# A change to a kernel

A Trainium2 kernel in raw Bass. Each change is traced through the code before it is run; then its result is given, and at the end why.

## The inputs

The reference program's inputs, by name, type and shape:

~~~text
x: float32 [64, 64, 512]
itok_B_0_7: int32 [64]
itok_B_0_6: int32 [64]
L0_cond_weights: float32 [8, 64, 64]
L0_ffn_w_gate_up: float32 [4096, 512]
L0_ffn_w_proj: float32 [512, 2048]
L1_cond_W: float32 [512, 512]
L1_cond_A: float32 [8, 16, 512]
L1_cond_Bm: float32 [8, 512, 16]
L1_cond_scalings: float32 [8]
L1_ffn_router_w: float32 [4096, 512]
L1_ffn_router_b: float32 [4096]
L1_ffn_expert_w: float32 [8, 512, 512]
L1_ffn_expert_b: float32 [8, 512]
~~~

## The kernel

This version passes the check below. Parts that the changes do not touch are left out, as marked.

~~~python
from contextlib import ExitStack
import concourse.bass as bass
from concourse import mybir
F32 = mybir.dt.float32
F32R = mybir.dt.float32r
BF16 = mybir.dt.bfloat16
I32 = mybir.dt.int32
U16 = mybir.dt.uint16
ALU = mybir.AluOpType
ACT = mybir.ActivationFunctionType
AX = mybir.AxisListType
P = 128
D = 512
DC = D // P
NB_SAMPLES = 64
C = 64
T = NB_SAMPLES * C
BLK = 512
SUB = BLK // P
NBLK = T // BLK
SPB = BLK // C
HID = 4 * D
HC = HID // P
GROUP = 64
E = 8
RANK = 16
NT = T // P
PT = 8
KT = 12
KD = 2
EPS = 1.1920928955078125e-07
SCALE_FLOOR = 1.0011717677116394e-08
UW = 2 * D
UNITS = [u for j in range(HC) for u in ([("up", j), ("down", j // 2)] if j % 2 == 0 else [("up", j)])]
NU = len(UNITS)
def units_of(j):
    return [k for k, u in enumerate(UNITS) if u == ("up", j) or (j % 2 == 0 and u == ("down", j // 2))]
FRONT_AT = {1: ("t0",), 2: ("t1",), 3: ("xa",), 5: ("h0",), 7: ("h1",)}
def names_in_order(first):
    mix = ["mix0", "mix1"]
    if first:
        q = []
        for j in range(HC):
            q.append(f"gu{j}")
            if j + 2 < HC:
                q += [f"q{k}" for k in units_of(j + 2)]
        return ["q0", "q1", "q2"] + mix + q
    names = mix + ["ss"]
    for j in range(HC):
        names.append(f"gu{j}")
        names += FRONT_AT.get(j, ())
    return names
FIRST = names_in_order(True)
REST = names_in_order(False)
TAIL = ["ss", "t0", "t1", "xa", "h0", "h1"]
def use(i, name):
    if isinstance(i, int):
        if i == 0:
            n = FIRST.index(name)
        elif i == NBLK:
            n = len(FIRST) + (NBLK - 1) * len(REST) + TAIL.index(name)
        else:
            n = len(FIRST) + (i - 1) * len(REST) + REST.index(name)
        return n, n
    base = len(FIRST) - len(REST) + REST.index(name)
    return i * len(REST) + base, base
assert len(REST) % 2 == 0 and len(FIRST) % 2 == 0
def build(nc, x, idx7, idx6, cond_w, w_ffn, WcT, AT, Bt, scal, rwT, rb, ewT, eb, out):
    h_dram = nc.dram_tensor("h_scratch", (NT, P, DC, 2, P), F32, kind="Internal").ap()
    lead_dram = nc.dram_tensor("lead_scratch", (NT, P, D), F32, kind="Internal").ap()
    code_dram = nc.dram_tensor("code_scratch", (NT, P, 2 * D), BF16, kind="Internal").ap()
    x1_dram = nc.dram_tensor("x1_scratch", (T, D), F32, kind="Internal").ap()
    root = ExitStack()
    with root:
        def sb(name, shape, dt, ctx=root):
            return ctx.enter_context(nc.sbuf_tensor(name, shape, dt))
        def pb(name, shape, ctx=root, dt=F32):
            return ctx.enter_context(nc.psum_tensor(name, shape, dt))
        def sem(name):
            return root.enter_context(nc.semaphore(name))
        ident = sb("ident", [P, P], F32)
        pa = ExitStack()
        group_mean = sb("group_mean", [P, P], BF16, pa)
        wgu = sb("wgu", [P, DC, 2 * HID], F32R, pa)
        wpj = sb("wpj", [P, HC, D], F32R, pa)
        wc_hi = sb("wc_hi", [P, DC, D], F32R, pa)
        wc_lo = sb("wc_lo", [P, DC, D], F32R, pa)
        a_hi = sb("a_hi", [P, DC, P], F32R, pa)
        a_lo = sb("a_lo", [P, DC, P], F32R, pa)
        b_hi = sb("b_hi", [P, D], F32R, pa)
        b_lo = sb("b_lo", [P, D], F32R, pa)
        x_res = sb("x_res", [P, SUB, D], F32, pa)
        x_mix = sb("x_mix", [P, SUB, D], F32, pa)
        mixw = sb("mixw", [P, SUB, P], F32, pa)
        y_hi = sb("y_hi", [P, DC, BLK], F32R, pa)
        y_lo = sb("y_lo", [P, DC, BLK], F32R, pa)
        gate = sb("gate", [P, 2, BLK], F32, pa)
        hid = sb("hid", [P, 2, BLK], F32, pa)
        hid_hi = sb("hid_hi", [P, 2, BLK], F32R, pa)
        hid_lo = sb("hid_lo", [P, 2, BLK], F32R, pa)
        sq = sb("sq", [P, BLK], F32, pa)
# ... lines 102 to 107 left out
        idx_i = sb("idx_i", [P, NB_SAMPLES], I32, pa)
        adapter_i = sb("adapter_i", [P, 1], I32, pa)
        adapter_f = sb("adapter_f", [P, 1], F32, pa)
        scal_sb = sb("scal_sb", [P, 1], F32, pa)
        lmask = sb("lmask", [P, NB_SAMPLES], F32, pa)
        pq = ExitStack()
        q_raw = sb("q_raw", [P, 3, UW], F32, pq)
# ... lines 115 to 122 left out
        xa = sb("xa", [P, BLK], F32, pa)
# ... lines 124 to 126 left out
        slot = [pb(f"slot{s}", [P, 2, BLK], pa) for s in range(2)]
        pj = [pb(f"pj{s}", [P, D], pa) for s in range(SUB)]
# ... lines 129 to 137 left out
        HO = D // 2
# ... lines 139 to 151 left out
        L = sb("L", [P, 2, E, HO], F32, p2)
# ... lines 153 to 175 left out
        raw_small = sem("raw_small")
        small_in = sem("small_in")
        consts = sem("consts")
        dconst = sem("dconst")
        lm = sem("lm")
        ident_ready = sem("ident_ready")
        w_hi_ready = sem("w_hi_ready")
        w_lo_ready = sem("w_lo_ready")
        subject_in = sem("subject_in")
        xmix_in = sem("xmix_in")
        mixw_in = sem("mixw_in")
        xres_in = sem("xres_in")
        qraw_in = [sem(f"qraw_in{b}") for b in range(3)]
        filled = sem("filled")
        drained = sem("drained")
        act_half = sem("act_half")
        gate_ready = sem("gate_ready")
        hi_ready = sem("hi_ready")
        sq_ready = sem("sq_ready")
        lo_ready = sem("lo_ready")
        ss_ready = sem("ss_ready")
        proj_done = sem("proj_done")
# ... lines 198 to 202 left out
        h_stored = sem("h_stored")
        q_in = sem("q_in")
# ... lines 205 to 233 left out
        exp_step = sem("exp_step")
        out_done = [sem("out_done0"), sem("out_done1")]
        block = root.enter_context(nc.Block())
        A_USES = len(FIRST) + (NBLK - 1) * len(REST) + len(TAIL)
        def l1_use(l, name):
            return use(l + 1, name)
        def act_halves(i, k):
            if isinstance(i, int) and i == 0:
                return k
            return 2 + (i - 1) * 6 + k
# ... lines 244 to 247 left out
        XB = x.rearrange("(i s p) t -> i p s t", s=SUB, p=P)
        X1B = x1_dram.rearrange("(i s p) t -> i p s t", s=SUB, p=P)
        HB = h_dram.rearrange("(i s) p c v k -> i c v p s k", s=SUB)
        HT = h_dram.rearrange("n p c v k -> n p (c v k)")
        OT = out.rearrange("(n p) d -> n p d", p=P)
        X1T = x1_dram.rearrange("(n p) d -> n p d", p=P)
        RWT = rwT.rearrange("(c p) (e o) -> e p c o", p=P, o=D)
        EWT = ewT.rearrange("(c p) (e o) -> e p c o", p=P, o=D)
        def one(ap, i):
            if isinstance(i, int):
                return ap[i]
            names = " ".join("abcdef"[:len(ap.shape) - 1])
            return ap[bass.ds(i, 1)].rearrange(f"z {names} -> (z a) {names[2:]}"
                                               .replace("(z a)", "(z a)"))
        @block.sync
        def _(sp):
            def gather_mix(i):
                for q in range(SPB):
                    v = sp.value_load(subject_i[0:1, bass.ds(i * SPB + q, 1)], min_val=0, max_val=E - 1)
                    r = (q % 2) * C
                    sp.dma_start(mixw[r:r + C, q // 2, r:r + C],
                                 cond_w[bass.ds(v * C, C), :]).then_inc(mixw_in, 16)
            def load_h(n, u):
                sp.dma_start(hb[:, u, :, :, :].bitcast(F32).rearrange("p c v k -> p (c v k)"), one(HT, n)).then_inc(hb_in[u], 16)
            sp.dma_start(subject_i[:, :], idx7).then_inc(subject_in, 16)
            for k in range(NU):
                if k >= 3:
                    sp.wait_ge(q_in, 2 * (k - 2))
                sp.dma_start(q_raw[:, k % 3, :], w_ffn[k]).then_inc(qraw_in[k % 3], 16)
                if k == 2:
                    sp.dma_start(x_mix[:, :, :], one(XB, 0)).then_inc(xmix_in, 16)
                    sp.dma_start(hid[:, 0, :].rearrange("p (c n) -> p c n", c=DC),
                                 AT.rearrange("(c p) n -> p c n", p=P)).then_inc(raw_small, 16)
                    sp.dma_start(hid[:, 1, :], Bt).then_inc(raw_small, 16)
                    sp.dma_start(x_res[:, :, :], WcT.rearrange("(c p) n -> p c n", p=P)).then_inc(raw_small, 16)
                    sp.dma_start(idx_i[:, :], idx6).then_inc(small_in, 16)
                    sp.dma_start(scal_sb[:, :], scal).then_inc(small_in, 16)
                    sp.wait_ge(dconst, 1)
                    sp.wait_ge(subject_in, 16)
                    gather_mix(0)
            sp.wait_ge(w_lo_ready, 3)
            sp.dma_start(x_res[:, :, :], one(XB, 0)).then_inc(xres_in, 16)
            with sp.Fori(1, NBLK) as i:
                mixed = sp.snap(use(i - 1, "mix1")[0] + 1)
                sp.wait_ge(drained, mixed)
                sp.dma_start(x_mix[:, :, :], one(XB, i)).then_inc(xmix_in, 16)
                gather_mix(i)
            sp.wait_ge(drained, use(NBLK - 1, f"gu{HC - 1}")[0] + 1)
            sp.dma_start(bias_sb[:, :, :, :], rb).then_inc(braw_in, 16)
            for e in range(E):
                sp.dma_start(rraw[:, e, :, :], RWT[e]).then_inc(rraw_in[e], 16)
                if e == 3:
                    sp.wait_ge(filled, use(NBLK, "t1")[0] + 1)
                    sp.wait_ge(x1_stored, 16 * NBLK)
                    load_h(0, 0)
# ... lines 303 to 379 left out
        @block.scalar
        def _(act):
            def small_weights():
                act.wait_ge(raw_small, 48)
                nc.scalar.activation(wc_hi[:, :, :], x_res[:, :, :], ACT.Copy).then_inc(w_hi_ready, 1)
                nc.scalar.activation(a_hi[:, :, :], hid[:, 0, :].rearrange("p (c n) -> p c n", c=DC), ACT.Copy).then_inc(w_hi_ready, 1)
                nc.scalar.activation(b_hi[:, :], hid[:, 1, :], ACT.Copy).then_inc(w_hi_ready, 1)
            def mix(i):
                for u in range(2):
                    n, s = use(i, f"mix{u}")
                    act.wait_ge(filled, n + 1)
                    nc.scalar.activation(y_hi[:, 2 * u:2 * u + 2, :], slot[s % 2][:, :, :], ACT.Copy)\
                        .then_inc(act_half, 1)
            def quant_in(k):
                act.wait_ge(qraw_in[k % 3], 16 * (k // 3 + 1))
                if k >= 3:
                    act.wait_ge(q_done, k - 2)
                nc.scalar.activation(q_mag[:, k % 3, :], q_raw[:, k % 3, :], ACT.Abs).then_inc(q_in, 1)
                nc.scalar.activation(q_sign[:, k % 3, :], q_raw[:, k % 3, :], ACT.Sign).then_inc(q_in, 1)
            def quant_out(k):
                act.wait_ge(q_done, k + 1)
                what, j = UNITS[k]
                if what == "up":
                    nc.scalar.activation(wgu[:, :, 2 * j * P:(2 * j + 2) * P],
                                         q_res[:, k % 2, :].rearrange("p (c k) -> p c k", c=DC), ACT.Copy).then_inc(w_done, 1)
                else:
                    nc.scalar.activation(wpj[:, 2 * j:2 * j + 2, :],
                                         q_res[:, k % 2, :].rearrange("p (c k) -> p c k", c=2), ACT.Copy).then_inc(w_done, 1)
            def silu(i, j):
                n, s = use(i, f"gu{j}")
                act.wait_ge(filled, n + 1)
                if not (isinstance(i, int) and j < 2):
                    act.wait_ge(drained, (use(i, f"gu{j - 2}")[0] if j >= 2 else use(i, "mix0")[0]) + 1)
                nc.scalar.activation(gate[:, j % 2, :], slot[s % 2][:, 0, :], ACT.Silu).then_inc(gate_ready, 1)
            def hidden(i, j):
                act.wait_ge(drained, use(i, f"gu{j}")[0] + 1)
                if not (isinstance(i, int) and j < 2):
                    act.wait_ge(proj_done, i * HC + (j - 1))
                nc.scalar.activation(hid_hi[:, j % 2, :], hid[:, j % 2, :], ACT.Copy).then_inc(hi_ready, 1)
                if not (isinstance(i, int) and j == 0):
                    act.wait_ge(ss_ready, i * HC + j)
                nc.scalar.activation(sq[:, :], hid[:, j % 2, :], ACT.Square).then_inc(sq_ready, 1)
            def turn(l, u):
                n, s = l1_use(l, f"t{u}")
                act.wait_ge(filled, n + 1)
                nc.scalar.activation(x1t_hi[:, 2 * u:2 * u + 2, :], slot[s % 2][:, :, :], ACT.Copy).then_inc(act_half, 1)
                if u == 1 and not (isinstance(l, int) and l == NBLK - 1):
                    act.wait_ge(x1_stored, (l + 1) * 16)
                    act.dma_start(x_res[:, :, :], one(XB, l + 1)).then_inc(xres_in, 16)
            def adapt(l):
                act.wait_ge(xa_masked, l + 1)
                nc.scalar.activation(xa_hi[:, :], xa[:, :], ACT.Copy).then_inc(xa_hi_ready, 1)
# ... lines 432 to 446 left out
            def store_h(l, u):
                copy_h(l, u)
                send_h(l, u)
            def store_x1(i):
                act.wait_ge(x1_ready, (i + 1) * SUB)
                act.dma_start(one(X1B, i), x_res[:, :, :]).then_inc(x1_stored, 16)
            for k in range(3):
                quant_in(k)
            quant_out(0)
            small_weights()
            mix(0)
            quant_in(3)
            for j in range(HC):
                if j == 0:
                    quant_out(1)
                silu(0, j)
                for k in units_of(j + 1):
                    quant_out(k)
                hidden(0, j)
                for k in units_of(j + 2):
                    if k + 1 < NU and k + 1 > 3:
                        quant_in(k + 1)
            with act.Fori(1, NBLK) as i:
                mix(i)
                for j in range(HC):
                    silu(i, j)
# ... lines 473 to 505 left out
            def seed(s, b):
                nc.scalar.activation(plane[b][:, :, :], bias_sb[:, s, 2 * b:2 * b + 2, :], ACT.Copy).then_inc(seeded, 1)
# ... lines 508 to 571 left out
            def load_h(n, u):
                act.dma_start(hb[:, u, :, :, :].bitcast(F32).rearrange("p c v k -> p (c v k)"), one(HT, n)).then_inc(hb_in[u], 16)
# ... lines 574 to 580 left out
        @block.vector
        def _(dve):
            nc.vector.memset(mixw[:, :, :], 0.0).then_inc(dconst, 1)
            nc.vector.memset(ones_col[:, :], 1.0).then_inc(dconst, 1)
            nc.vector.memset(group_mean[:, :], 0.0).then_inc(dconst, 1)
            dve.wait_ge(dconst, 3)
            for g in range(P // GROUP):
                o = slice(g * GROUP, (g + 1) * GROUP)
                nc.vector.memset(group_mean[o, o], 1.0 / GROUP).then_inc(dconst, 1)
            def small_weights():
                dve.wait_ge(w_hi_ready, 3)
                nc.vector.tensor_tensor(wc_lo[:, :, :], x_res[:, :, :], wc_hi[:, :, :].bitcast(F32), ALU.subtract).then_inc(w_lo_ready, 1)
                nc.vector.tensor_tensor(a_lo[:, :, :], hid[:, 0, :].rearrange("p (c n) -> p c n", c=DC),
                                        a_hi[:, :, :].bitcast(F32), ALU.subtract).then_inc(w_lo_ready, 1)
                nc.vector.tensor_tensor(b_lo[:, :], hid[:, 1, :], b_hi[:, :].bitcast(F32), ALU.subtract).then_inc(w_lo_ready, 1)
                dve.wait_ge(small_in, 32)
                dve.wait_ge(consts, 1)
                nc.vector.tensor_scalar(adapter_i[:, :], adapter_i[:, :], 4, None, ALU.logical_shift_right).then_inc(lm, 1)
                nc.vector.tensor_copy(lmask[:, :], idx_i[:, :]).then_inc(lm, 1)
                dve.wait_ge(lm, 2)
                nc.vector.tensor_copy(adapter_f[:, :], adapter_i[:, :]).then_inc(lm, 1)
                dve.wait_ge(lm, 3)
                nc.vector.tensor_scalar(lmask[:, :], lmask[:, :], adapter_f[:, 0:1], scal_sb[:, 0:1],
                                        ALU.is_equal, ALU.mult).then_inc(lm, 1)
            def mix(i):
                for u in range(2):
                    n, s = use(i, f"mix{u}")
                    dve.wait_ge(act_half, act_halves(i, u) + 1)
                    nc.vector.tensor_tensor(y_lo[:, 2 * u:2 * u + 2, :], slot[s % 2][:, :, :],
                                            y_hi[:, 2 * u:2 * u + 2, :].bitcast(F32), ALU.subtract).then_inc(drained, 1)
            def quant(k):
                n, s = use(0, f"q{k}")
                dve.wait_ge(filled, n + 1)
                mag, sign, res_k = q_mag[:, k % 3, :], q_sign[:, k % 3, :], q_res[:, k % 2, :]
                nc.vector.tensor_scalar(q_scale[:, :], slot[s % 2][:, :, :].rearrange("p a n -> p (a n)"),
                                        SCALE_FLOOR, None, ALU.max).then_inc(drained, 1)
                dve.wait_ge(drained, n + 1)
                nc.vector.tensor_tensor(q_gap[:, :], q_scale[:, :], mag, ALU.subtract).then_inc(q_step, 1)
# ... lines 619 to 625 left out
                dve.wait_ge(q_step, 4 * k + 4)
                dve.wait_ge(q_in, 2 * k + 2)
                nc.vector.tensor_tensor(res_k, res_k, sign, ALU.mult).then_inc(q_done, 1)
            def product(i, j):
                n, s = use(i, f"gu{j}")
                dve.wait_ge(gate_ready, i * HC + (j + 1))
                if not (isinstance(i, int) and j < 2):
                    dve.wait_ge(sq_ready, i * HC + (j - 1))
                    dve.wait_ge(lo_ready, i * HC + (j - 1))
                elif j == 0:
                    dve.wait_ge(w_lo_ready, 3)
                nc.vector.tensor_tensor(hid[:, j % 2, :], gate[:, j % 2, :], slot[s % 2][:, 1, :], ALU.mult).then_inc(drained, 1)
            def low_and_squares(i, j):
                dve.wait_ge(hi_ready, i * HC + (j + 1))
                if not (isinstance(i, int) and j < 2):
                    dve.wait_ge(proj_done, i * HC + (j - 1))
                nc.vector.tensor_tensor(hid_lo[:, j % 2, :], hid[:, j % 2, :], hid_hi[:, j % 2, :].bitcast(F32),
                                        ALU.subtract).then_inc(lo_ready, 1)
                dve.wait_ge(sq_ready, i * HC + (j + 1))
                if j == 0:
                    if not isinstance(i, int):
                        dve.wait_ge(filled, use(i, "ss")[0] + 1)
                    nc.vector.tensor_copy(sumsq[:, :], sq[:, :]).then_inc(ss_ready, 1)
                else:
                    dve.wait_ge(ss_ready, i * HC + j)
                    nc.vector.tensor_tensor(sumsq[:, :], sumsq[:, :], sq[:, :], ALU.add).then_inc(ss_ready, 1)
            def hidden(i, j):
                product(i, j)
                low_and_squares(i, j)
            def finish(i):
                n, s = use(i + 1, "ss")
                dve.wait_ge(filled, n + 1)
                dve.wait_ge(proj_done, (i + 1) * HC)
                if not (isinstance(i, int) and i == 0):
                    dve.wait_ge(inv_ready, i)
                nc.vector.tensor_scalar(var[:, :], slot[s % 2][:, 0, 0:SUB], 1.0 / HID, EPS, ALU.mult, ALU.add).then_inc(drained, 1)
                dve.wait_ge(inv_ready, i + 1)
                dve.wait_ge(xres_in, 16 * (i + 1))
                for k in range(SUB):
                    nc.vector.scalar_tensor_tensor(x_res[:, k, :], pj[k][:, :], inv[:, k:k + 1], x_res[:, k, :],
                                                   ALU.mult, ALU.add).then_inc(x1_ready, 1)
            def turn(l, u):
                n, s = l1_use(l, f"t{u}")
                dve.wait_ge(act_half, l1_halves(l, u) + 1)
                nc.vector.tensor_tensor(x1t_lo[:, 2 * u:2 * u + 2, :], slot[s % 2][:, :, :],
                                        x1t_hi[:, 2 * u:2 * u + 2, :].bitcast(F32), ALU.subtract).then_inc(drained, 1)
            def adapt(l):
                n, s = l1_use(l, "xa")
                dve.wait_ge(filled, n + 1)
                if isinstance(l, int):
                    m = lmask[:, l * SPB:(l + 1) * SPB]
                else:
                    m = lmask[:, bass.ds(l * SPB, SPB)]
                nc.vector.tensor_tensor(xa[:, :].rearrange("p (b c) -> p b c", c=C),
                                        slot[s % 2][:, 0, :].rearrange("p (b c) -> p b c", c=C),
                                        m.unsqueeze(2).to_broadcast([P, SPB, C]), ALU.mult).then_inc(xa_masked, 1)
                dve.wait_ge(xa_hi_ready, l + 1)
                nc.vector.tensor_tensor(xa_lo[:, :], xa[:, :], xa_hi[:, :].bitcast(F32), ALU.subtract).then_inc(drained, 1)
            def split_h(l, u):
                n, s = l1_use(l, f"h{u}")
                dve.wait_ge(act_half, l1_halves(l, 2 + u) + 1)
                nc.vector.tensor_tensor(ht[:, :, 1, :], slot[s % 2][:, :, :], ht[:, :, 0, :].bitcast(F32),
                                        ALU.subtract).then_inc(drained, 1)
            for k in range(3):
                quant(k)
            mix(0)
            small_weights()
            for j in range(HC):
                product(0, j)
                units = units_of(j + 2)
                if units:
                    quant(units[0])
                low_and_squares(0, j)
                for k in units[1:]:
                    quant(k)
            with dve.Fori(1, NBLK) as i:
                mix(i)
                finish(i - 1)
                for j in range(HC):
# ... lines 705 to 734 left out
            FIELD = 0x7F800000
            FOLD = 0x7B80
# ... lines 737 to 877 left out
        def _(pe):
            mm = nc.tensor.matmul
            def take(n):
                if not (isinstance(n, int) and n < 2):
                    pe.wait_ge(drained, n - 1)
            def mix(i):
                pe.wait_ge(xmix_in, (i + 1) * 16)
                pe.wait_ge(mixw_in, (i + 1) * (16 * SPB))
                for u in range(2):
                    n, s = use(i, f"mix{u}")
                    take(n)
                    for b in range(2):
                        c = 2 * u + b
                        for k in range(SUB):
                            last = mm(slot[s % 2][:, b, k * P:(k + 1) * P], x_mix[:, k, c * P:(c + 1) * P], mixw[:, k, :],
                                      start=True, stop=True)
                    last.then_inc(filled, 1)
            def quant(k):
                n, s = use(0, f"q{k}")
                take(n)
                pe.wait_ge(q_in, 2 * k + 1)
                for b in range(2):
                    last = mm(slot[s % 2][:, b, :], group_mean[:, :], q_mag[:, k % 3, b * D:(b + 1) * D], start=True, stop=True)
                last.then_inc(filled, 1)
            def gu(i, j):
                n, s = use(i, f"gu{j}")
                take(n)
                if j == 0:
                    pe.wait_ge(drained, use(i, "mix1")[0] + 1)
                if isinstance(i, int):
                    pe.wait_ge(w_done, units_of(j)[-1] + 1)
                for g in range(2):
                    r = 2 * j + g
                    for c in range(DC):
                        for v, y in enumerate((y_hi, y_lo)):
                            last = mm(slot[s % 2][:, g, :], wgu[:, c, r * P:(r + 1) * P], y[:, c, :],
                                      start=(c == 0 and v == 0), stop=(c == DC - 1 and v == 1))
                last.then_inc(filled, 1)
            def proj(i, j):
                pe.wait_ge(lo_ready, i * HC + (j + 1))
                if j == 0 and not (isinstance(i, int) and i == 0):
                    pe.wait_ge(x1_ready, i * SUB)
                for k in range(SUB):
                    for v, h in enumerate((hid_hi, hid_lo)):
                        last = mm(pj[k][:, :], h[:, j % 2, k * P:(k + 1) * P], wpj[:, j, :],
                                  start=(j == 0 and v == 0), stop=(j == HC - 1 and v == 1))
                last.then_inc(proj_done, 1)
            def squares(i):
                n, s = use(i + 1, "ss")
                take(n)
                pe.wait_ge(ss_ready, (i + 1) * HC)
                for k in range(SUB):
                    last = mm(slot[s % 2][:, 0, k:k + 1], sumsq[:, k * P:(k + 1) * P], ones_col[:, :], start=True, stop=True)
                last.then_inc(filled, 1)
            def turn(l, u):
                pe.wait_ge(x1_ready, (l + 1) * SUB)
                n, s = l1_use(l, f"t{u}")
                take(n)
                for b in range(2):
                    c = 2 * u + b
                    for k in range(SUB):
                        last = nc.tensor.transpose(slot[s % 2][:, b, k * P:(k + 1) * P],
                                                   x_res[:, k, c * P:(c + 1) * P], ident[:, :])
                last.then_inc(filled, 1)
            def adapt(l):
                n, s = l1_use(l, "xa")
                take(n)
                pe.wait_ge(drained, l1_use(l, "t1")[0] + 1)
                prods = [(w, y, c) for c in range(DC) for w, y in ((a_hi, x1t_hi), (a_hi, x1t_lo), (a_lo, x1t_hi))]
                for q, (w, y, c) in enumerate(prods):
                    last = mm(slot[s % 2][:, 0, :], w[:, c, :], y[:, c, :], start=(q == 0), stop=(q == len(prods) - 1))
                last.then_inc(filled, 1)
            def linear(l, u):
                n, s = l1_use(l, f"h{u}")
                take(n)
                for b in range(2):
# ... lines 954 to 959 left out
                    if u == 0 and b == 0:
                        pe.wait_ge(drained, l1_use(l, "xa")[0] + 1)
                    mm(slot[s % 2][:, b, :], b_hi[:, o], xa_hi[:, :], start=False, stop=False)
                    mm(slot[s % 2][:, b, :], b_hi[:, o], xa_lo[:, :], start=False, stop=False)
                    last = mm(slot[s % 2][:, b, :], b_lo[:, o], xa_hi[:, :], start=False, stop=True)
                last.then_inc(filled, 1)
            pe.wait_ge(dconst, 3 + P // GROUP)
            for k in range(3):
                quant(k)
            mix(0)
            pe.wait_ge(ident_ready, 2)
            for j in range(HC):
                gu(0, j)
                for k in units_of(j + 2):
                    quant(k)
                if j >= 1:
                    proj(0, j - 1)
            with pe.Fori(1, NBLK) as i:
                mix(i)
                proj(i - 1, HC - 1)
                squares(i - 1)
# ... lines 981 to 1061 left out
def kernel(**inputs):
# ... lines 1063 to 1085 left out
    for name, a in laid_out.items():
        a = np.ascontiguousarray(a)
        arrays[f"in_{name}"] = a
        args.append(nc.dram_tensor(f"in_{name}", a.shape, mybir.dt.from_np(a.dtype), kind="ExternalInput").ap())
    args.append(nc.dram_tensor("out_0", (T, D), F32, kind="ExternalOutput").ap())
# ... lines 1091 to 1094 left out
~~~

## The check

Each version is built for the chip and then run in the instruction-level simulator with its race detector on. The run must end, and the outputs must be finite and agree with the reference within bounds. A version can fail by a data race, a semaphore race, a deadlock, NaN or inf, wrong values, a read of memory that it has not written, or a refusal by the build. The simulator fills memory that was never written with NaN and refuses most reads of bytes that still belong to an earlier tile. The race detector takes semaphore waits and drains, with what follows from them, as order. Queue order serves between TensorE's matmuls and transposes, except in the row-tile case below; on another engine it does not order a compute instruction's write after an earlier compute instruction's read, whatever the distance. It also counts as data races, when nothing orders them, two engines on one PSUM bank and 32-partition quadrant, reads included; two matmuls from different row tiles of one tiling mode into one bank and quadrant; and two Pool instructions in which different Q7 cores both read or both write the same 16 partitions, the cores being counted from each operand's start partition. A wait on an engine's compute instruction covers its earlier compute instructions. Most reads of SBUF or PSUM bytes last written under another tensor's name are refused, padding included.

## Change 1, to the kernel above

~~~diff
--- before.py
+++ after.py
@@ -36,39 +36,56 @@
 def units_of(j):
     return [k for k, u in enumerate(UNITS) if u == ("up", j) or (j % 2 == 0 and u == ("down", j // 2))]
 FRONT_AT = {1: ("t0",), 2: ("t1",), 3: ("xa",), 5: ("h0",), 7: ("h1",)}
-def names_in_order(first):
-    mix = ["mix0", "mix1"]
-    if first:
-        q = []
-        for j in range(HC):
-            q.append(f"gu{j}")
-            if j + 2 < HC:
-                q += [f"q{k}" for k in units_of(j + 2)]
-        return ["q0", "q1", "q2"] + mix + q
-    names = mix + ["ss"]
-    for j in range(HC):
-        names.append(f"gu{j}")
-        names += FRONT_AT.get(j, ())
-    return names
-FIRST = names_in_order(True)
-REST = names_in_order(False)
+RING = 6
+AHEAD = 2
+GU_ORDER = []
+FIRST = ["q0", "q1", "q2", "mix0@0", "mix1@0", "mix0@1", "mix1@1"]
+for _j in range(HC):
+    FIRST.append(f"gu{_j}@0")
+    GU_ORDER.append((0, _j))
+    if _j + 2 < HC:
+        FIRST += [f"q{k}" for k in units_of(_j + 2)]
+    if _j >= AHEAD:
+        FIRST.append(f"gu{_j - AHEAD}@1")
+        GU_ORDER.append((1, _j - AHEAD))
+SECOND = ["ss"] + [f"gu{_j}" for _j in range(HC - AHEAD, HC)] + ["t0", "t1", "xa", "h0", "h1"]
+GU_ORDER += [(1, _j) for _j in range(HC - AHEAD, HC)]
+REST = ["mix0", "mix1", "ss"]
+for _j in range(HC):
+    REST.append(f"gu{_j}")
+    REST += FRONT_AT.get(_j, ())
 TAIL = ["ss", "t0", "t1", "xa", "h0", "h1"]
+KEPT = list(range(HC - RING, HC - 1))
+SECOND_ORDER = KEPT + list(range(HC - RING)) + [HC - 1]
+def second_slot(p):
+    if p == HC - 1:
+        return (HC - 1) % RING
+    return KEPT[p % len(KEPT)] % RING
 def use(i, name):
     if isinstance(i, int):
-        if i == 0:
+        if i < 2 and f"{name}@{i}" in FIRST:
+            n = FIRST.index(f"{name}@{i}")
+        elif i == 0:
             n = FIRST.index(name)
+        elif i == 1:
+            n = len(FIRST) + SECOND.index(name)
         elif i == NBLK:
-            n = len(FIRST) + (NBLK - 1) * len(REST) + TAIL.index(name)
+            n = len(FIRST) + len(SECOND) + (NBLK - 2) * len(REST) + TAIL.index(name)
         else:
-            n = len(FIRST) + (i - 1) * len(REST) + REST.index(name)
+            n = len(FIRST) + len(SECOND) + (i - 2) * len(REST) + REST.index(name)
         return n, n
-    base = len(FIRST) - len(REST) + REST.index(name)
+    base = len(FIRST) + len(SECOND) - 2 * len(REST) + REST.index(name)
     return i * len(REST) + base, base
-assert len(REST) % 2 == 0 and len(FIRST) % 2 == 0
+def gu_count(i, j):
+    return GU_ORDER.index((i, j)) if isinstance(i, int) and i < 2 else i * HC + j
+def first_block(i):
+    return isinstance(i, int) and i == 0
+assert len(REST) % 2 == 0 and len(FIRST) % 2 == 0 and len(SECOND) % 2 == 0
 def build(nc, x, idx7, idx6, cond_w, w_ffn, WcT, AT, Bt, scal, rwT, rb, ewT, eb, out):
     h_dram = nc.dram_tensor("h_scratch", (NT, P, DC, 2, P), F32, kind="Internal").ap()
     lead_dram = nc.dram_tensor("lead_scratch", (NT, P, D), F32, kind="Internal").ap()
     code_dram = nc.dram_tensor("code_scratch", (NT, P, 2 * D), BF16, kind="Internal").ap()
+    hid_dram = nc.dram_tensor("hid_scratch", (HC - RING, P, BLK), F32, kind="Internal").ap()
     x1_dram = nc.dram_tensor("x1_scratch", (T, D), F32, kind="Internal").ap()
     root = ExitStack()
     with root:
@@ -83,6 +100,10 @@
         group_mean = sb("group_mean", [P, P], BF16, pa)
         wgu = sb("wgu", [P, DC, 2 * HID], F32R, pa)
         wpj = sb("wpj", [P, HC, D], F32R, pa)
+        py = ExitStack()
+        y1_hi = sb("y1_hi", [P, DC, BLK], F32R, py)
+        y1_lo = sb("y1_lo", [P, DC, BLK], F32R, py)
+        py.close()
         wc_hi = sb("wc_hi", [P, DC, D], F32R, pa)
         wc_lo = sb("wc_lo", [P, DC, D], F32R, pa)
         a_hi = sb("a_hi", [P, DC, P], F32R, pa)
@@ -92,6 +113,8 @@
         x_res = sb("x_res", [P, SUB, D], F32, pa)
         x_mix = sb("x_mix", [P, SUB, D], F32, pa)
         mixw = sb("mixw", [P, SUB, P], F32, pa)
+        mixw1 = sb("mixw1", [P, SUB, P], F32, pa)
+        hid1 = sb("hid1", [P, RING, BLK], F32, pa)
         y_hi = sb("y_hi", [P, DC, BLK], F32R, pa)
         y_lo = sb("y_lo", [P, DC, BLK], F32R, pa)
         gate = sb("gate", [P, 2, BLK], F32, pa)
@@ -185,6 +208,10 @@
         xmix_in = sem("xmix_in")
         mixw_in = sem("mixw_in")
         xres_in = sem("xres_in")
+        xmix1_in = sem("xmix1_in")
+        mixw1_in = sem("mixw1_in")
+        hid1_out = [sem(f"hid1_out{s}") for s in range(RING)]
+        hid1_in = [sem(f"hid1_in{s}") for s in range(RING)]
         qraw_in = [sem(f"qraw_in{b}") for b in range(3)]
         filled = sem("filled")
         drained = sem("drained")
@@ -234,7 +261,7 @@
         exp_step = sem("exp_step")
         out_done = [sem("out_done0"), sem("out_done1")]
         block = root.enter_context(nc.Block())
-        A_USES = len(FIRST) + (NBLK - 1) * len(REST) + len(TAIL)
+        A_USES = len(FIRST) + len(SECOND) + (NBLK - 2) * len(REST) + len(TAIL)
         def l1_use(l, name):
             return use(l + 1, name)
         def act_halves(i, k):
@@ -261,37 +288,56 @@
                                                .replace("(z a)", "(z a)"))
         @block.sync
         def _(sp):
-            def gather_mix(i):
+            def gather_mix(i, w, done):
                 for q in range(SPB):
                     v = sp.value_load(subject_i[0:1, bass.ds(i * SPB + q, 1)], min_val=0, max_val=E - 1)
                     r = (q % 2) * C
-                    sp.dma_start(mixw[r:r + C, q // 2, r:r + C],
-                                 cond_w[bass.ds(v * C, C), :]).then_inc(mixw_in, 16)
+                    sp.dma_start(w[r:r + C, q // 2, r:r + C],
+                                 cond_w[bass.ds(v * C, C), :]).then_inc(done, 16)
             def load_h(n, u):
                 sp.dma_start(hb[:, u, :, :, :].bitcast(F32).rearrange("p c v k -> p (c v k)"), one(HT, n)).then_inc(hb_in[u], 16)
+            def keep_hid(j):
+                sp.wait_ge(drained, use(1, f"gu{j}")[0] + 1)
+                sp.dma_start(hid_dram[j], hid1[:, j % RING, :]).then_inc(hid1_out[j % RING], 16)
+            def fetch_hid(r):
+                p = len(KEPT) + r
+                sp.wait_ge(hid1_out[r % RING], 16 * (r // RING + 1))
+                sp.wait_ge(lo_ready, HC + r + 1)
+                sp.wait_ge(sq_ready, HC + r + 1)
+                sp.dma_start(hid1[:, second_slot(p), :], hid_dram[r]).then_inc(hid1_in[second_slot(p)], 16)
             sp.dma_start(subject_i[:, :], idx7).then_inc(subject_in, 16)
-            for k in range(NU):
-                if k >= 3:
-                    sp.wait_ge(q_in, 2 * (k - 2))
+            sp.dma_start(hid[:, 0, :].rearrange("p (c n) -> p c n", c=DC),
+                         AT.rearrange("(c p) n -> p c n", p=P)).then_inc(raw_small, 16)
+            sp.dma_start(hid[:, 1, :], Bt).then_inc(raw_small, 16)
+            sp.wait_ge(dconst, 2)
+            sp.wait_ge(subject_in, 16)
+            gather_mix(0, mixw, mixw_in)
+            sp.dma_start(x_res[:, :, :], one(XB, 1)).then_inc(xmix1_in, 16)
+            gather_mix(1, mixw1, mixw1_in)
+            sp.dma_start(idx_i[:, :], idx6).then_inc(small_in, 16)
+            sp.dma_start(scal_sb[:, :], scal).then_inc(small_in, 16)
+            for k in range(3, NU):
+                sp.wait_ge(q_in, 2 * (k - 2))
                 sp.dma_start(q_raw[:, k % 3, :], w_ffn[k]).then_inc(qraw_in[k % 3], 16)
-                if k == 2:
-                    sp.dma_start(x_mix[:, :, :], one(XB, 0)).then_inc(xmix_in, 16)
-                    sp.dma_start(hid[:, 0, :].rearrange("p (c n) -> p c n", c=DC),
-                                 AT.rearrange("(c p) n -> p c n", p=P)).then_inc(raw_small, 16)
-                    sp.dma_start(hid[:, 1, :], Bt).then_inc(raw_small, 16)
-                    sp.dma_start(x_res[:, :, :], WcT.rearrange("(c p) n -> p c n", p=P)).then_inc(raw_small, 16)
-                    sp.dma_start(idx_i[:, :], idx6).then_inc(small_in, 16)
-                    sp.dma_start(scal_sb[:, :], scal).then_inc(small_in, 16)
-                    sp.wait_ge(dconst, 1)
-                    sp.wait_ge(subject_in, 16)
-                    gather_mix(0)
+                if k == 5:
+                    sp.wait_ge(drained, use(1, "mix1")[0] + 1)
+                    sp.dma_start(x_mix[:, :, :], WcT.rearrange("(c p) n -> p c n", p=P)).then_inc(raw_small, 16)
+                    sp.dma_start(x_res[:, :, :], one(XB, 0)).then_inc(xres_in, 16)
+                for j in range(HC - RING):
+                    if k == units_of(j + RING)[0]:
+                        keep_hid(j)
+            for r in range(3):
+                fetch_hid(r)
             sp.wait_ge(w_lo_ready, 3)
-            sp.dma_start(x_res[:, :, :], one(XB, 0)).then_inc(xres_in, 16)
-            with sp.Fori(1, NBLK) as i:
+            sp.dma_start(x_mix[:, :, :], one(XB, 2)).then_inc(xmix_in, 16)
+            gather_mix(2, mixw, mixw_in)
+            for r in range(3, HC - RING):
+                fetch_hid(r)
+            with sp.Fori(3, NBLK) as i:
                 mixed = sp.snap(use(i - 1, "mix1")[0] + 1)
                 sp.wait_ge(drained, mixed)
                 sp.dma_start(x_mix[:, :, :], one(XB, i)).then_inc(xmix_in, 16)
-                gather_mix(i)
+                gather_mix(i, mixw, mixw_in)
             sp.wait_ge(drained, use(NBLK - 1, f"gu{HC - 1}")[0] + 1)
             sp.dma_start(bias_sb[:, :, :, :], rb).then_inc(braw_in, 16)
             for e in range(E):
@@ -380,15 +426,19 @@
         @block.scalar
         def _(act):
             def small_weights():
-                act.wait_ge(raw_small, 48)
-                nc.scalar.activation(wc_hi[:, :, :], x_res[:, :, :], ACT.Copy).then_inc(w_hi_ready, 1)
+                act.wait_ge(raw_small, 32)
                 nc.scalar.activation(a_hi[:, :, :], hid[:, 0, :].rearrange("p (c n) -> p c n", c=DC), ACT.Copy).then_inc(w_hi_ready, 1)
                 nc.scalar.activation(b_hi[:, :], hid[:, 1, :], ACT.Copy).then_inc(w_hi_ready, 1)
+            def linear_weights():
+                act.wait_ge(raw_small, 48)
+                act.wait_ge(filled, use(1, f"gu{HC - 1}")[0] + 1)
+                nc.scalar.activation(wc_hi[:, :, :], x_mix[:, :, :], ACT.Copy).then_inc(w_hi_ready, 1)
             def mix(i):
+                y = y1_hi if isinstance(i, int) and i == 1 else y_hi
                 for u in range(2):
                     n, s = use(i, f"mix{u}")
                     act.wait_ge(filled, n + 1)
-                    nc.scalar.activation(y_hi[:, 2 * u:2 * u + 2, :], slot[s % 2][:, :, :], ACT.Copy)\
+                    nc.scalar.activation(y[:, 2 * u:2 * u + 2, :], slot[s % 2][:, :, :], ACT.Copy)\
                         .then_inc(act_half, 1)
             def quant_in(k):
                 act.wait_ge(qraw_in[k % 3], 16 * (k // 3 + 1))
@@ -408,17 +458,31 @@
             def silu(i, j):
                 n, s = use(i, f"gu{j}")
                 act.wait_ge(filled, n + 1)
-                if not (isinstance(i, int) and j < 2):
+                if isinstance(i, int) and i < 2:
+                    k = gu_count(i, j)
+                    if k >= 2:
+                        act.wait_ge(drained, use(GU_ORDER[k - 2][0], f"gu{GU_ORDER[k - 2][1]}")[0] + 1)
+                else:
+                    k = j
                     act.wait_ge(drained, (use(i, f"gu{j - 2}")[0] if j >= 2 else use(i, "mix0")[0]) + 1)
-                nc.scalar.activation(gate[:, j % 2, :], slot[s % 2][:, 0, :], ACT.Silu).then_inc(gate_ready, 1)
+                nc.scalar.activation(gate[:, k % 2, :], slot[s % 2][:, 0, :], ACT.Silu).then_inc(gate_ready, 1)
+            def high_and_square(i, j, h):
+                if not (first_block(i) and j < 2):
+                    act.wait_ge(proj_done, i * HC + (j - 1))
+                nc.scalar.activation(hid_hi[:, j % 2, :], h, ACT.Copy).then_inc(hi_ready, 1)
+                if not (first_block(i) and j == 0):
+                    act.wait_ge(ss_ready, i * HC + j)
+                nc.scalar.activation(sq[:, :], h, ACT.Square).then_inc(sq_ready, 1)
             def hidden(i, j):
                 act.wait_ge(drained, use(i, f"gu{j}")[0] + 1)
-                if not (isinstance(i, int) and j < 2):
-                    act.wait_ge(proj_done, i * HC + (j - 1))
-                nc.scalar.activation(hid_hi[:, j % 2, :], hid[:, j % 2, :], ACT.Copy).then_inc(hi_ready, 1)
-                if not (isinstance(i, int) and j == 0):
-                    act.wait_ge(ss_ready, i * HC + j)
-                nc.scalar.activation(sq[:, :], hid[:, j % 2, :], ACT.Square).then_inc(sq_ready, 1)
+                high_and_square(i, j, hid[:, j % 2, :])
+            def second_hidden(p):
+                j = SECOND_ORDER[p]
+                if j in KEPT or j == HC - 1:
+                    act.wait_ge(drained, use(1, f"gu{j}")[0] + 1)
+                else:
+                    act.wait_ge(hid1_in[second_slot(p)], 16 * (j // len(KEPT) + 1))
+                high_and_square(1, p, hid1[:, second_slot(p), :])
             def turn(l, u):
                 n, s = l1_use(l, f"t{u}")
                 act.wait_ge(filled, n + 1)
@@ -451,10 +515,14 @@
                 act.wait_ge(x1_ready, (i + 1) * SUB)
                 act.dma_start(one(X1B, i), x_res[:, :, :]).then_inc(x1_stored, 16)
             for k in range(3):
+                act.dma_start(q_raw[:, k % 3, :], w_ffn[k]).then_inc(qraw_in[k % 3], 16)
+            act.dma_start(x_mix[:, :, :], one(XB, 0)).then_inc(xmix_in, 16)
+            for k in range(3):
                 quant_in(k)
+            mix(0)
             quant_out(0)
+            mix(1)
             small_weights()
-            mix(0)
             quant_in(3)
             for j in range(HC):
                 if j == 0:
@@ -466,7 +534,25 @@
                 for k in units_of(j + 2):
                     if k + 1 < NU and k + 1 > 3:
                         quant_in(k + 1)
-            with act.Fori(1, NBLK) as i:
+                if j >= AHEAD:
+                    silu(1, j - AHEAD)
+            second_hidden(0)
+            for j in range(HC - AHEAD, HC):
+                silu(1, j)
+            linear_weights()
+            store_x1(0)
+            for p in range(1, HC):
+                second_hidden(p)
+                if p in (2, 3):
+                    turn(0, p - 2)
+                if p == 5:
+                    adapt(0)
+                if p == 8:
+                    store_h(0, 0)
+                if p == 11:
+                    store_h(0, 1)
+            act.wait_ge(h_stored, 128)
+            with act.Fori(2, NBLK) as i:
                 mix(i)
                 for j in range(HC):
                     silu(i, j)
@@ -581,15 +667,15 @@
         @block.vector
         def _(dve):
             nc.vector.memset(mixw[:, :, :], 0.0).then_inc(dconst, 1)
+            nc.vector.memset(mixw1[:, :, :], 0.0).then_inc(dconst, 1)
             nc.vector.memset(ones_col[:, :], 1.0).then_inc(dconst, 1)
             nc.vector.memset(group_mean[:, :], 0.0).then_inc(dconst, 1)
-            dve.wait_ge(dconst, 3)
+            dve.wait_ge(dconst, 4)
             for g in range(P // GROUP):
                 o = slice(g * GROUP, (g + 1) * GROUP)
                 nc.vector.memset(group_mean[o, o], 1.0 / GROUP).then_inc(dconst, 1)
             def small_weights():
-                dve.wait_ge(w_hi_ready, 3)
-                nc.vector.tensor_tensor(wc_lo[:, :, :], x_res[:, :, :], wc_hi[:, :, :].bitcast(F32), ALU.subtract).then_inc(w_lo_ready, 1)
+                dve.wait_ge(w_hi_ready, 2)
                 nc.vector.tensor_tensor(a_lo[:, :, :], hid[:, 0, :].rearrange("p (c n) -> p c n", c=DC),
                                         a_hi[:, :, :].bitcast(F32), ALU.subtract).then_inc(w_lo_ready, 1)
                 nc.vector.tensor_tensor(b_lo[:, :], hid[:, 1, :], b_hi[:, :].bitcast(F32), ALU.subtract).then_inc(w_lo_ready, 1)
@@ -602,12 +688,16 @@
                 dve.wait_ge(lm, 3)
                 nc.vector.tensor_scalar(lmask[:, :], lmask[:, :], adapter_f[:, 0:1], scal_sb[:, 0:1],
                                         ALU.is_equal, ALU.mult).then_inc(lm, 1)
+            def linear_weights():
+                dve.wait_ge(w_hi_ready, 3)
+                nc.vector.tensor_tensor(wc_lo[:, :, :], x_mix[:, :, :], wc_hi[:, :, :].bitcast(F32), ALU.subtract).then_inc(w_lo_ready, 1)
             def mix(i):
+                hi, lo = (y1_hi, y1_lo) if isinstance(i, int) and i == 1 else (y_hi, y_lo)
                 for u in range(2):
                     n, s = use(i, f"mix{u}")
                     dve.wait_ge(act_half, act_halves(i, u) + 1)
-                    nc.vector.tensor_tensor(y_lo[:, 2 * u:2 * u + 2, :], slot[s % 2][:, :, :],
-                                            y_hi[:, 2 * u:2 * u + 2, :].bitcast(F32), ALU.subtract).then_inc(drained, 1)
+                    nc.vector.tensor_tensor(lo[:, 2 * u:2 * u + 2, :], slot[s % 2][:, :, :],
+                                            hi[:, 2 * u:2 * u + 2, :].bitcast(F32), ALU.subtract).then_inc(drained, 1)
             def quant(k):
                 n, s = use(0, f"q{k}")
                 dve.wait_ge(filled, n + 1)
@@ -628,22 +718,30 @@
                 nc.vector.tensor_tensor(res_k, res_k, sign, ALU.mult).then_inc(q_done, 1)
             def product(i, j):
                 n, s = use(i, f"gu{j}")
-                dve.wait_ge(gate_ready, i * HC + (j + 1))
-                if not (isinstance(i, int) and j < 2):
+                dve.wait_ge(gate_ready, gu_count(i, j) + 1)
+                if not (first_block(i) and j < 2):
                     dve.wait_ge(sq_ready, i * HC + (j - 1))
                     dve.wait_ge(lo_ready, i * HC + (j - 1))
                 elif j == 0:
-                    dve.wait_ge(w_lo_ready, 3)
-                nc.vector.tensor_tensor(hid[:, j % 2, :], gate[:, j % 2, :], slot[s % 2][:, 1, :], ALU.mult).then_inc(drained, 1)
-            def low_and_squares(i, j):
+                    dve.wait_ge(w_lo_ready, 2)
+                g = gu_count(i, j) % 2 if isinstance(i, int) else j % 2
+                nc.vector.tensor_tensor(hid[:, j % 2, :], gate[:, g, :], slot[s % 2][:, 1, :], ALU.mult).then_inc(drained, 1)
+            def second_product(j):
+                n, s = use(1, f"gu{j}")
+                dve.wait_ge(gate_ready, gu_count(1, j) + 1)
+                if j >= RING:
+                    dve.wait_ge(hid1_out[j % RING], 16 * (j // RING))
+                nc.vector.tensor_tensor(hid1[:, j % RING, :], gate[:, gu_count(1, j) % 2, :], slot[s % 2][:, 1, :],
+                                        ALU.mult).then_inc(drained, 1)
+            def low_and_squares(i, j, h):
                 dve.wait_ge(hi_ready, i * HC + (j + 1))
-                if not (isinstance(i, int) and j < 2):
+                if not (first_block(i) and j < 2):
                     dve.wait_ge(proj_done, i * HC + (j - 1))
-                nc.vector.tensor_tensor(hid_lo[:, j % 2, :], hid[:, j % 2, :], hid_hi[:, j % 2, :].bitcast(F32),
+                nc.vector.tensor_tensor(hid_lo[:, j % 2, :], h, hid_hi[:, j % 2, :].bitcast(F32),
                                         ALU.subtract).then_inc(lo_ready, 1)
                 dve.wait_ge(sq_ready, i * HC + (j + 1))
                 if j == 0:
-                    if not isinstance(i, int):
+                    if not first_block(i):
                         dve.wait_ge(filled, use(i, "ss")[0] + 1)
                     nc.vector.tensor_copy(sumsq[:, :], sq[:, :]).then_inc(ss_ready, 1)
                 else:
@@ -651,7 +749,9 @@
                     nc.vector.tensor_tensor(sumsq[:, :], sumsq[:, :], sq[:, :], ALU.add).then_inc(ss_ready, 1)
             def hidden(i, j):
                 product(i, j)
-                low_and_squares(i, j)
+                low_and_squares(i, j, hid[:, j % 2, :])
+            def second_hidden(p):
+                low_and_squares(1, p, hid1[:, second_slot(p), :])
             def finish(i):
                 n, s = use(i + 1, "ss")
                 dve.wait_ge(filled, n + 1)
@@ -689,16 +789,34 @@
             for k in range(3):
                 quant(k)
             mix(0)
+            mix(1)
             small_weights()
             for j in range(HC):
                 product(0, j)
                 units = units_of(j + 2)
                 if units:
                     quant(units[0])
-                low_and_squares(0, j)
+                low_and_squares(0, j, hid[:, j % 2, :])
                 for k in units[1:]:
                     quant(k)
-            with dve.Fori(1, NBLK) as i:
+                if j >= AHEAD:
+                    second_product(j - AHEAD)
+            finish(0)
+            for j in range(HC - AHEAD, HC):
+                second_product(j)
+            second_hidden(0)
+            linear_weights()
+            for p in range(1, HC):
+                second_hidden(p)
+                if p in (2, 3):
+                    turn(0, p - 2)
+                if p == 5:
+                    adapt(0)
+                if p == 8:
+                    split_h(0, 0)
+                if p == 11:
+                    split_h(0, 1)
+            with dve.Fori(2, NBLK) as i:
                 mix(i)
                 finish(i - 1)
                 for j in range(HC):
@@ -881,15 +999,21 @@
                 if not (isinstance(n, int) and n < 2):
                     pe.wait_ge(drained, n - 1)
             def mix(i):
-                pe.wait_ge(xmix_in, (i + 1) * 16)
-                pe.wait_ge(mixw_in, (i + 1) * (16 * SPB))
+                second = isinstance(i, int) and i == 1
+                if second:
+                    pe.wait_ge(xmix1_in, 16)
+                    pe.wait_ge(mixw1_in, 16 * SPB)
+                else:
+                    pe.wait_ge(xmix_in, 16 if first_block(i) else i * 16)
+                    pe.wait_ge(mixw_in, 16 * SPB if first_block(i) else i * (16 * SPB))
+                data, w = (x_res, mixw1) if second else (x_mix, mixw)
                 for u in range(2):
                     n, s = use(i, f"mix{u}")
                     take(n)
                     for b in range(2):
                         c = 2 * u + b
                         for k in range(SUB):
-                            last = mm(slot[s % 2][:, b, k * P:(k + 1) * P], x_mix[:, k, c * P:(c + 1) * P], mixw[:, k, :],
+                            last = mm(slot[s % 2][:, b, k * P:(k + 1) * P], data[:, k, c * P:(c + 1) * P], w[:, k, :],
                                       start=True, stop=True)
                     last.then_inc(filled, 1)
             def quant(k):
@@ -904,22 +1028,24 @@
                 take(n)
                 if j == 0:
                     pe.wait_ge(drained, use(i, "mix1")[0] + 1)
-                if isinstance(i, int):
+                if first_block(i):
                     pe.wait_ge(w_done, units_of(j)[-1] + 1)
+                hi, lo = (y1_hi, y1_lo) if isinstance(i, int) and i == 1 else (y_hi, y_lo)
                 for g in range(2):
                     r = 2 * j + g
                     for c in range(DC):
-                        for v, y in enumerate((y_hi, y_lo)):
+                        for v, y in enumerate((hi, lo)):
                             last = mm(slot[s % 2][:, g, :], wgu[:, c, r * P:(r + 1) * P], y[:, c, :],
                                       start=(c == 0 and v == 0), stop=(c == DC - 1 and v == 1))
                 last.then_inc(filled, 1)
-            def proj(i, j):
+            def proj(i, j, w=None):
+                w = j if w is None else w
                 pe.wait_ge(lo_ready, i * HC + (j + 1))
-                if j == 0 and not (isinstance(i, int) and i == 0):
+                if j == 0 and not first_block(i):
                     pe.wait_ge(x1_ready, i * SUB)
                 for k in range(SUB):
                     for v, h in enumerate((hid_hi, hid_lo)):
-                        last = mm(pj[k][:, :], h[:, j % 2, k * P:(k + 1) * P], wpj[:, j, :],
+                        last = mm(pj[k][:, :], h[:, j % 2, k * P:(k + 1) * P], wpj[:, w, :],
                                   start=(j == 0 and v == 0), stop=(j == HC - 1 and v == 1))
                 last.then_inc(proj_done, 1)
             def squares(i):
@@ -963,18 +1089,35 @@
                     mm(slot[s % 2][:, b, :], b_hi[:, o], xa_lo[:, :], start=False, stop=False)
                     last = mm(slot[s % 2][:, b, :], b_lo[:, o], xa_hi[:, :], start=False, stop=True)
                 last.then_inc(filled, 1)
-            pe.wait_ge(dconst, 3 + P // GROUP)
+            pe.wait_ge(dconst, 4 + P // GROUP)
             for k in range(3):
                 quant(k)
             mix(0)
+            mix(1)
             pe.wait_ge(ident_ready, 2)
             for j in range(HC):
                 gu(0, j)
                 for k in units_of(j + 2):
                     quant(k)
+                if j >= AHEAD:
+                    gu(1, j - AHEAD)
                 if j >= 1:
                     proj(0, j - 1)
-            with pe.Fori(1, NBLK) as i:
+            proj(0, HC - 1)
+            squares(0)
+            for j in range(HC - AHEAD, HC):
+                gu(1, j)
+            for p in range(HC - 1):
+                proj(1, p, SECOND_ORDER[p])
+                if p in (1, 2):
+                    turn(0, p - 1)
+                if p == 4:
+                    adapt(0)
+                if p == 6:
+                    linear(0, 0)
+                if p == 9:
+                    linear(0, 1)
+            with pe.Fori(2, NBLK) as i:
                 mix(i)
                 proj(i - 1, HC - 1)
                 squares(i - 1)
~~~

### Trace

1. The hunks in order.
- Schedule: FIRST now interleaves blocks 0 and 1; SECOND, GU_ORDER, KEPT, SECOND_ORDER and `second_slot` are new.
- `use` gets new bases. `hid_dram` is added.
- `y1_hi`/`y1_lo` are allocated in `py`, which closes at once, so `wc_hi`/`wc_lo` can take their bytes.
- `mixw1` (2 KiB) and `hid1` (12 KiB) are added, with semaphores `xmix1_in`, `mixw1_in`, `hid1_out[6]`, `hid1_in[6]`.
- SP: AT and Bt load first, XB 1 goes to `x_res`, WcT to `x_mix` at k == 5; tiles are kept and fetched.
- ACT: `small_weights` splits off `linear_weights`; ACT issues the first q_raw and x_mix loads; block 1 is peeled.
- DVE: an extra memset, the same split, `second_product`, and block 1 peeled.
- PE: block 1 mix, gu and proj with permuted weights.

2. Use counts. FIRST has 7 + 16 gu@0 + 21 q + 14 gu@1 = 58 entries, SECOND 1 + 2 + 5 = 8, REST 24; all are even. Block 2 `mix0` is 66; the dynamic base is 66 − 48 + 0 = 18, and 2·24 + 18 = 66. PE order in trip j (gu 0, quants, gu 1), DVE order (product, first quant, low, other quants, `second_product`) and FIRST agree. After the loop, DVE `finish(0)` drains ss and then products 14 and 15, as SECOND lists them. This closes.

3. Gate slots. GU_ORDER is (0,0), (0,1), (0,2), (1,0), (0,3), (1,1) and so on. `silu` waits for the drain of entry k−2 before it writes `gate[:, k % 2, :]`, and `second_product` reads by `gu_count(1, j) % 2`. Block 2 starts at count 32, even, which matches `j % 2`. Closed by `use(GU_ORDER[k - 2][0], ...)`.

4. The hid1 ring. Tiles 0 to 9 are stored from slots 0..5, 0..3. Product 6 waits `hid1_out[0]` ≥ 16, product 12 waits ≥ 32, and product 15 (slot 3) waits for tile 9's store. KEPT 10..14 occupy slots 4, 5, 0, 1, 2. Fetch r=0 has p=5, slot 4, and waits `lo_ready` and `sq_ready` ≥ 17, so p=0 has been read. Fetch r=9 has p=14, slot 2, and waits ≥ 26, so p=9 in slot 2 has been read. The reader waits `16 * (j // 5 + 1)`: 16 for r=0 and 32 for r=5 on slot 4. DRAM reads of tile 6 wait `hid1_out[0]` ≥ 32. Does a later store share a count with an earlier one? Store 6 is issued after product 6, which already saw store 0 complete. No mixing.

5. Can keeping deadlock? `keep_hid(0)` follows the q_raw load of the first unit of j=6 and waits for gu 0 of block 1, drained in trip 2. That trip needs quants only up to `units_of(4)`, which are already loaded. The same offset holds for j=9, after the first unit of 15: gu 9 comes in trip 11 and needs units of 13. No cycle.

6. Aliased y1 and wc. `y1_hi` is last read by gu(1, 15). ACT waits `filled >= use(1, "gu15")[0] + 1` before writing `wc_hi`; DVE writes `wc_lo` after `w_hi_ready` ≥ 3. The matmul completion orders both, and on PE wc is read only by the later `linear`. Closed.

7. x_mix and x_res. SP waits `drained` ≥ 7 before loading WcT into `x_mix` and XB 0 into `x_res`. FIRST puts mix1@1 at index 6, so both mixes have been read. `x_mix` gets XB 2 after `w_lo_ready` ≥ 3, which covers both readers of WcT. Bytes are safe.

8. mixw and memsets. `dconst` ≥ 2 covers the mixw and mixw1 memsets, the first two DVE increments. `mixw_in` receives 128 for block 0, and gather 2 comes only after `w_lo_ready` 3, beyond the PE wait of 128. Block 2 waits 256. `xmix_in` is 16 and then 32. Closed.

9. raw_small. Three DMAs increment it:
`sp.dma_start(hid[:, 0, :]..., AT...).then_inc(raw_small, 16)`, the Bt load, and at k == 5 `sp.dma_start(x_mix[:, :, :], WcT...).then_inc(raw_small, 16)`.
The old wait took all of them, `raw_small` ≥ 48. The new one is `act.wait_ge(raw_small, 32)`, meant for AT and Bt. Is WcT issued only after that wait is met, or after AT and Bt have landed?

10. SP's path to WcT. k=3 waits `q_in` ≥ 2, k=4 ≥ 4, k=5 ≥ 6. ACT makes those six increments in quant_in(0), (1), (2), all before `small_weights()`; quant_in(3), which comes after it, would bring 7 and 8. SP then waits `drained` ≥ 7. The seven drains are q0, q1, q2, mix0@0, mix1@0, mix0@1, mix1@1. The last needs ACT's `act_half` from mix(1), which also precedes `small_weights()`. DVE's own `small_weights` comes after its mix(1), so it adds no order. The other SP waits, `dconst` ≥ 2 and `subject_in` ≥ 16, say nothing of AT or Bt.

11. Can another wait imply that AT and Bt landed? No printed wait of SP before its third load names `raw_small`. The DMA page of the Trainium skill says completion is not FIFO per issuing engine, and that two DMAs in flight on one semaphore can satisfy a count meant for the earlier ones. AT and Bt being issued far earlier is not order.

12. The finding stands: WcT's increment is unordered with the wait of 32. The later 48 wait is sound because it takes all three.

13. Remaining places. `small_in` is waited at its full 32. `qraw_in[0]`: SP's load 3 follows `q_in` ≥ 2, after ACT's wait for load 0. `xres_in` 16 for XB 0 comes before ACT's turn(0,1) load. In `proj(1, p, SECOND_ORDER[p])` the weight index is permuted while start and stop go by p, giving each tile its own weight. `second_hidden(0)` on DVE waits `filled` for ss before overwriting sumsq. The `h_stored` wait of 128 rests on `send_h`, which is left out. The space total cannot be formed from the printed lines.

14. Weighing. Counts, slots, aliasing and bytes close. The `raw_small` wait of 32 is unordered with a third 16 on every schedule, because its lack of order is structural. The forecast is a semaphore race at ACT's `small_weights`.

Verdict before the run: it fails with a semaphore race (chance of passing: 9 in 100).

### Result

The version passed the check.

## Why change 1 passed

A near version deadlocked:

~~~text
DeadlockException: Deadlock detected!
simulate(): machine quiescent with 10 timeline(s) still parked — deadlock:
  Core 0: ACT waits for PE, PE waits for ACT.
  The program has branches, so an instruction said to be still to come may never run.
  Core 0: ACT is stuck at I-1030 (EventSemaphore, just before kernel.py:468): filled (Sem129) is 14 and must be >= 16. PE I-5003 (Matmult, kernel.py:1024) would add 1, but comes 1 instruction after I-5002, where PE is stuck; 81 more instructions would add to it.
[cut]
~~~

From that version to this one:

~~~diff
--- before.py
+++ after.py
@@ -531,10 +531,10 @@
                 for k in units_of(j + 1):
                     quant_out(k)
-                if j >= AHEAD:
-                    silu(1, j - AHEAD)
                 hidden(0, j)
                 for k in units_of(j + 2):
                     if k + 1 < NU and k + 1 > 3:
                         quant_in(k + 1)
+                if j >= AHEAD:
+                    silu(1, j - AHEAD)
             second_hidden(0)
             for j in range(HC - AHEAD, HC):
~~~

What could most easily break is the position of `silu(1, j - AHEAD)` in ACT's block-0 loop. In trip 2, FIRST puts gu2@0 at 12, q6 at 13, q7 at 14 and gu0@1 at 15, so `silu(1, 0)` waits `filled` ≥ 16.

PE reaches gu0@1 only after `quant(7)`, which waits `q_in` ≥ 15. Those increments begin in `quant_in(7)`, which ACT issues in trip 2 from `quant_in(k + 1)` with k = 6. Here `silu(1, j - AHEAD)` follows that loop, so PE can run q7 and gu0@1.

The near version called `silu` before `hidden(0, j)` and the `quant_in` loop. ACT waited for gu0@1, PE for q_mag of unit 7. The message agrees: `filled` is 14 and must be 16, "ACT waits for PE, PE waits for ACT". That PE's stuck wait is the `q_in` one is derived from the code; the message does not name it.

The deciding rule comes from the code: an engine stopped in a wait never issues the later increment its partner needs.

The wait that the trace forecast as a fault, `raw_small` ≥ 32, is in the passing version and the simulator did not report it. WcT's increment would be safe if ordered after the wait, or after the AT and Bt increments that the wait counts; the printed code does not put it after the wait. The Trainium skill's DMA page says such shared counts can pass early; on a chip this is not run.

The trace in hindsight. The forecast was wrong. Steps 9 and 10 read the increments correctly: WcT's 16 is not held behind `act.wait_ge(raw_small, 32)`. Step 14 is right that the third 16 is unordered with the wait "on every schedule". Its false step is the forecast: steps 12 and 14 took WcT's increment for something the checker would report as a semaphore race. Being unordered with the wait is not enough for a race: the third 16 must also not be ordered after the AT and Bt increments that the wait counts.

No step visited the real risk. Step 3 checked only the gate slots and the drain wait of `silu`. Step 5 tested a cycle only for SP's `keep_hid`. Neither set ACT's order `hidden`, `quant_in(k + 1)`, `silu(1, j - AHEAD)` against PE's order `quant(k)`, `gu(1, j - AHEAD)`. Counting trip 2, with `filled` ≥ 16 against `q_in` ≥ 15, would have shown before the run that this place was tight and closed.

To carry over. When a second block's work is interleaved into a pipelined loop, walk one trip on each engine and check that every increment the partner needs for its earlier uses is issued before the new wait. Keep a DMA increment that is only unordered with a wait apart from one that is also not ordered after the increments that the wait counts.
